# A change to a kernel

A Trainium2 kernel in raw Bass. Each change is traced through the code before it is run; then its result is given, and at the end why.

## The inputs

From the reference program:

~~~python
kernel_name = 'mk_flamingo_gated_d1_seqx_r4_173a1c'
~~~

The reference program's inputs, by name, type and shape:

~~~text
x: float32 [2, 1024, 256]
ctx_1024: float32 [2, 154, 256]
mask_BxS2_bf1: bool [2, 154]
g_xattn: float32 [1]
g_ffn: float32 [1]
L0_xattn_Wq: float32 [256, 256]
L0_xattn_bq: float32 [256]
L0_xattn_Wk: float32 [256, 256]
L0_xattn_bk: float32 [256]
L0_xattn_Wv: float32 [256, 256]
L0_xattn_bv: float32 [256]
L0_xattn_Wo: float32 [256, 256]
L0_xattn_bo: float32 [256]
L0_ffn_Wg: float32 [256, 8]
L0_ffn_W1: float32 [8, 256, 1024]
L0_ffn_b1: float32 [8, 1024]
L0_ffn_W2: float32 [8, 1024, 256]
L0_ffn_b2: float32 [8, 256]
~~~

## The kernel

This version passes the check below. Parts that the changes do not touch are left out, as marked.

~~~python
from contextlib import ExitStack
import concourse.bass as bass
import numpy as np
from concourse import mybir
P = 128
F32, F16, I32, U8 = mybir.dt.float32, mybir.dt.float16, mybir.dt.int32, mybir.dt.uint8
ALU = mybir.AluOpType
ACT = mybir.ActivationFunctionType
AX_X = mybir.AxisListType.X
N_HEADS = 16
TOP_K = 2
EPS = 1e-5
RSQRT_MAGIC = 0x5F3759DF
MASKED = -10000.0
TILES_PER_UNIT = 2
def build(nc, x, ctx, mask, g_xattn, g_ffn, wq, bq, wk, bk, wv, bv, wo, bo, wg, w1, b1, w2, b2, out):
    B, L, D = x.shape
    S = ctx.shape[1]
    E = wg.shape[1]
    F = w1.shape[2]
    N = B * L
    T = N // P
    HD = D // N_HEADS
    KC = D // P
    NPAIR = N_HEADS // 2
    UT = TILES_PER_UNIT * P
    U = N // UT
    UNITS_PER_BATCH = L // UT
    S2 = S - P
    SP = P + 32
    FC = F // P
    NT = (N * TOP_K + E * (P - 1)) // P
    TAB = NT + 2
    W_CHUNK = 1024
    W_SCALE = 64.0
    PLACES = 8
    LOOP = (NT - 5) // 2
    assert NT % 2 == 1
    assert D == 256 and HD == 16 and 0 < S2 <= 32 and E == 8
    ROW_ONE = 96
    ROW_MAX = 97
    ROWS = ROW_MAX + N_HEADS
    SCORE_SCALE = 1.0 / float(np.sqrt(HD))
    MASK_ADDEND = MASKED / SCORE_SCALE
    x_t = x.rearrange("b l d -> (b l) d").rearrange("(t p) d -> p t d", p=P)
    out_t = out[0:N, :].rearrange("(t p) d -> p t d", p=P)
    xn2_dram = nc.dram_tensor("xn2_scratch", [N, D], F32).ap()
    xn2_t = xn2_dram.rearrange("(t p) d -> p t d", p=P)
    es = ExitStack()
    with es:
        def sb(name, shape, dt=F32):
            return es.enter_context(nc.sbuf_tensor(name, shape, dt))
        def sem(name):
            return es.enter_context(nc.semaphore(name))
        X = sb("X", [P, T, D])
# ... lines 56 to 61 left out
        Z = sb("Z", [P, T, E])
# ... lines 63 to 66 left out
        with ExitStack() as es_setup:
# ... lines 68 to 71 left out
            WT_kv = sb("WT_kv", [P, 2, KC, D])
            ctxT = sb("ctxT", [P, KC, B, SP])
            ctxT_late = sb("ctxT_late", [P, KC, B, 4, SP - P])
            b1_nat = sb("b1_nat", [E * FC, P])
            bias_k, bias_v, bias_v_pad = sb("bias_k", [P, KC]), sb("bias_v", [P, D]), sb("bias_v_pad", [P, D])
# ... lines 77 to 83 left out
        with ExitStack() as es_attn:
            outer, es = es, es_attn
            WT_qo = sb("WT_qo", [P, 2, KC, D])
            kst = sb("kst", [P, B, NPAIR, 2, SP], F16)
            kst_late = sb("kst_late", [P, B, NPAIR, 2 * (SP - P)], F16)
            v_a = sb("v_a", [P, B, N_HEADS, HD + 1])
            v_b = sb("v_b", [P, B, 4, 4, HD + 1])
# ... lines 91 to 107 left out
            before = sb("before", [P, P], F16)
# ... lines 109 to 139 left out
        bank = [es.enter_context(nc.psum_tensor(f"bank{i}", [P, 512], F32)) for i in range(8)]
        XT_BANKS, Y_BANKS, H_BANKS = bank[4:6], bank[6:8], (bank[0:2], bank[2:4])
        INIT_BANKS = (bank[0], bank[1], bank[3], bank[6])
        S2_BANKS, PV_BANKS, A_BANK, Q_BANK, S1_BANKS = bank[0:2], bank[2:4], bank[4], bank[5], bank[6:8]
        x_loaded = [sem(f"x_loaded{u}") for u in range(U)]
        ctx_loaded, w_loaded, bias_loaded = sem("ctx_loaded"), sem("w_loaded"), sem("bias_loaded")
        zeroed, consts_made, select_made = sem("zeroed"), sem("consts_made"), sem("select_made")
        mask_row_made, tanh_made = sem("mask_row_made"), sem("tanh_made")
        setup_filled, setup_evac_act, setup_evac_dve = sem("setup_filled"), sem("setup_evac_act"), sem("setup_evac_dve")
        kv_filled, kv_made, kst_landed, kst_mid_landed, mask_made = sem("kv_filled"), sem("kv_made"), sem("kst_landed"), sem("kst_mid_landed"), sem("mask_made")
        v_made, ctx_late_made, kst_late_made = sem("v_made"), sem("ctx_late_made"), sem("kst_late_made")
        bo_gated = sem("bo_gated")
        dve_step = sem("dve_step")
        ln1_done, x_biased = sem("ln1_done"), sem("x_biased")
        a_filled, a_evac, q_filled, q_high, q_free = sem("a_filled"), sem("a_evac"), sem("q_filled"), sem("q_high"), sem("q_free")
        qst_landed = [sem(f"qst_landed{i}") for i in range(3)]
        max_landed = [sem(f"max_landed{i}") for i in range(3)]
        s1_filled, rowmax_done, negmax_done = sem("s1_filled"), sem("rowmax_done"), sem("negmax_done")
        s2_filled, exp_done, pv_done, attn_normed = sem("s2_filled"), sem("exp_done"), sem("pv_done"), sem("attn_normed")
        x2_done, ln2_done = sem("x2_done"), sem("ln2_done")
        xn2_stored = sem("xn2_stored")
        consts2_made = sem("consts2_made")
        w_staged, w_used, w_ready = [sem("w_staged0"), sem("w_staged1")], sem("w_used"), sem("w_ready")
        w_high = sem("w_high")
        exp_z_made, chosen_made, comb_made = sem("exp_z_made"), sem("chosen_made"), sem("comb_made")
        ranked, combT_filled, combT_made = sem("ranked"), sem("combT_filled"), sem("combT_made")
        at_place_made, tab_filled, tables_made = sem("at_place_made"), sem("tab_filled"), sem("tables_made")
        init_filled, init_added, init_stored = sem("init_filled"), sem("init_added"), sem("init_stored")
        cols_made, gather_issued, scatter_issued = sem("cols_made"), sem("gather_issued"), sem("scatter_issued")
        gathered = [sem("gathered0"), sem("gathered1")]
        xt_filled, xh_made, xl_made = sem("xt_filled"), sem("xh_made"), sem("xl_made")
        h_filled, gelu_done, hh_made, hl_made = sem("h_filled"), sem("gelu_done"), sem("hh_made"), sem("hl_made")
        y_filled, y_half_made, y_made, scattered = sem("y_filled"), sem("y_half_made"), sem("y_made"), sem("scattered")
        ITEMS = NPAIR + 2
        MAX_ITEMS = 3
        FRAMES = range(-2, U + 1)
        def live(u):
            return 0 <= u < U
        A_USES = [(k, u + d) for u in FRAMES for k, d in (("xT", 2), ("attnT", -1), ("maxT", 1), ("xn2T", -1)) if live(u + d)]
        Q_USES = [(k, u + d) for u in FRAMES for k, d in (("q", 2), ("wo", -1), ("logits", -1)) if live(u + d)]
        a_nth = {use: n + 1 for n, use in enumerate(A_USES)}
        q_nth = {use: n + 1 for n, use in enumerate(Q_USES)}
        QST_PER_USE, MAX_PER_USE = 12 * 16, 2 * 16
        KST_LANDED, KST_MID_LANDED = 16 * 8 * 2 * KC, 16 * 8 * KC
        def item_heads(i):
            return ("pair", i if i < 4 else i - 1) if i % 5 != 4 else ("late", i // 5)
        chunks = [(w1[e, k * P:(k + 1) * P, :], W1H, W1L, (e * KC + k) * F) for e in range(E) for k in range(KC)]
        chunks += [(w2[e, k * P:(k + 4) * P, :].rearrange("(c p) d -> p c d", p=P), W2[:, 0, :], W2[:, 1, :], (e * FC + k) * D)
                   for e in range(E) for k in range(0, FC, 4)]
        W_SLOTS = {u: tuple(range(2 * (u + 3), ITEMS)) if u < 0 else (1, 2, 3, 4, 6, 7) for u in FRAMES}
        w_steps = [(u, i) for u in FRAMES for i in W_SLOTS[u]]
        assert len(w_steps) >= 2 * len(chunks)
        first_chunk = {u + 2: w_steps.index((u, W_SLOTS[u][0])) // 2 for u in FRAMES if live(u + 2)}
        bias_at = {n: u for u, n in first_chunk.items()}
        def stack_keys(engine, grp, src, c, landed):
            for r in range(8):
                row = 32 * grp + 16 * (r % 2)
                engine.dma_start(kst[row:row + 16, :, 4 * c + r // 2, r % 2, 0:S],
                                 src[16 * r:16 * r + 16, c, :].rearrange("p (b s) -> p b s", b=B)).then_inc(landed, 16)
        block = es.enter_context(nc.Block())
        @block.sync
        def _(sp):
            sp.dma_start(ctx_a[:, :, :], ctx[:, 0:P, :].rearrange("b s d -> s b d")).then_inc(ctx_loaded, 16)
            sp.dma_start(ctx_b[:, :, :], ctx[:, P:S, :].rearrange("b s d -> s b d")).then_inc(ctx_loaded, 16)
            for u in range(2):
                sp.dma_start(X[:, 2 * u:2 * u + 2, :], x_t[:, 2 * u:2 * u + 2, :]).then_inc(x_loaded[u], 16)
            for n, w in enumerate((wq, wk, wv, wo)):
                sp.dma_start(W_nat[:, n, :, :], w.rearrange("(c p) d -> p c d", p=P)).then_inc(w_loaded, 16)
            for u in range(2, U):
                sp.dma_start(X[:, 2 * u:2 * u + 2, :], x_t[:, 2 * u:2 * u + 2, :]).then_inc(x_loaded[u], 16)
            sp.wait_ge(zeroed, 2)
            for c in range(KC):
                for grp, src in ((0, kh), (2, kl)):
                    sp.wait_ge(kv_made, 2 * c + grp // 2 + 1)
                    stack_keys(sp, grp, src, c, kst_landed)
            for u in FRAMES:
                if live(u + 2):
                    v = u + 2
                    if v >= 3:
                        sp.wait_ge(s2_filled, ITEMS * (v - 2))
                    sp.wait_ge(q_high, v + 1)
                    for grp in (0, 2):
                        for r in range(4):
                            sp.dma_start(qst[v % 3][32 * grp:32 * grp + 32, r:NPAIR:4, :],
                                         qh[32 * r:32 * r + 32, :, :]).then_inc(qst_landed[v % 3], 16)
                    sp.wait_ge(q_free, q_nth["q", v])
                    for r in range(4):
                        sp.dma_start(qst[v % 3][32:64, r:NPAIR:4, :],
                                     ql[32 * r:32 * r + 32, :, :]).then_inc(qst_landed[v % 3], 16)
                if live(u + 1):
# ... lines 230 to 236 left out
                    v = u - 1
                    sp.wait_ge(ln2_done, v + 1)
                    sp.dma_start(xn2_t[:, 2 * v:2 * v + 2, :], xn2[:, :, :]).then_inc(xn2_stored, 16)
            for q in range(4):
                sp.wait_ge(init_added, 2 * q + 2)
                sp.dma_start(out_t[:, 4 * q:4 * q + 4, :], X[:, 4 * q:4 * q + 4, :]).then_inc(init_stored, 16)
            sp.dma_start(out[N:N + P, :], X[:, 0, :]).then_inc(init_stored, 16)
            sp.wait_ge(init_stored, 16 * 5)
        @block.gpsimd
        def _(pool):
            nc.gpsimd.memset(kst[:, 0, :, :, :], 0.0).then_inc(zeroed, 1)
            nc.gpsimd.memset(kst[:, 1, :, :, :], 0.0).then_inc(zeroed, 1)
            nc.gpsimd.memset(ident[:, :], 0.0).then_inc(zeroed, 1)
            nc.gpsimd.memset(pad_mask[:, :], 1.0).then_inc(zeroed, 1)
            pool.wait_ge(zeroed, 4)
            nc.gpsimd.affine_select(out=ident[:, :], in_=ident[:, :], compare_op=ALU.not_equal, fill=1.0, base=0,
                                    pattern=[[-1, P]], channel_multiplier=1).then_inc(consts_made, 1)
            for j in range(4):
                pool.wait_ge(consts_made, j + 1)
                part = pad_mask[32 * j:32 * j + 32, :]
                nc.gpsimd.affine_select(out=part, in_=part, compare_op=ALU.is_ge, fill=0.0, base=S2 - 1,
                                        pattern=[[0, 1]], channel_multiplier=-1).then_inc(consts_made, 1)
            pool.wait_ge(consts_made, 5)
            for b in range(B):
                if b:
                    pool.wait_ge(select_made, b)
                sel = kst[ROW_ONE:ROW_ONE + 32, b, :, :, 0:S].rearrange("p n a s -> p (n a) s")
                nc.gpsimd.affine_select(out=sel, in_=sel, compare_op=ALU.not_equal, fill=1.0, base=-1,
                                        pattern=[[-1, N_HEADS], [0, S]], channel_multiplier=1).then_inc(select_made, 1)
            def load(n):
                src = chunks[n][0]
                dst = W_stage[n % 2][:, :]
                if len(src.shape) == 3:
                    dst = dst.rearrange("p (c d) -> p c d", c=4)
                pool.dma_start(dst, src).then_inc(w_staged[n % 2], 16)
            load(0)
            load(1)
            for c in range(KC):
                pool.wait_ge(kv_made, 2 * c + 1)
                stack_keys(pool, 1, kh, c, kst_mid_landed)
            pool.wait_ge(bo_gated, 1)
            for n, (_, high, low, at) in enumerate(chunks):
                stage = W_stage[n % 2]
                if n in bias_at:
                    u = bias_at[n]
                    pool.wait_ge(ln1_done, u + 1)
                    nc.gpsimd.tensor_tensor(X[:, 2 * u:2 * u + 2, :], X[:, 2 * u:2 * u + 2, :],
                                            bias_o[:, :].unsqueeze(1).broadcast_to([P, 2, D]), ALU.add).then_inc(x_biased, 1)
                pool.wait_ge(w_high, n + 1)
                if n == E * KC:
                    pool.wait_ge(kst_late_made, 1)
                nc.gpsimd.tensor_tensor(low[:, at:at + W_CHUNK], stage[:, :], high[:, at:at + W_CHUNK], ALU.subtract).then_inc(w_ready, 1)
                if n + 2 < len(chunks):
                    pool.wait_ge(w_ready, n + 1)
                    load(n + 2)
            pool.wait_ge(q_free, len(Q_USES))
            pool.wait_ge(xn2_stored, 16 * U)
            nc.gpsimd.memset(ones[:, :], 1.0).then_inc(consts2_made, 1)
            nc.gpsimd.memset(before[:, :], 1.0).then_inc(consts2_made, 1)
            nc.gpsimd.memset(lower[:, :, :], 1.0).then_inc(consts2_made, 1)
            pool.wait_ge(consts2_made, 3)
            nc.gpsimd.affine_select(out=before[:, :], in_=before[:, :], compare_op=ALU.is_gt, fill=0.0, base=0,
                                    pattern=[[1, P]], channel_multiplier=-1).then_inc(consts2_made, 1)
            nc.gpsimd.affine_select(out=lower[:, :, :], in_=lower[:, :, :], compare_op=ALU.is_gt, fill=0.0, base=0,
                                    pattern=[[1, E], [-1, E]], channel_multiplier=0).then_inc(consts2_made, 1)
            exact = dict(allow_small_or_imprecise_dtypes=True)
            nc.gpsimd.iota(iota_slot[:, :], pattern=[[1, P]], base=0, channel_multiplier=0, **exact).then_inc(consts2_made, 1)
            nc.gpsimd.iota(iota_tile[:, :], pattern=[[1, TAB]], base=0, channel_multiplier=0, **exact).then_inc(consts2_made, 1)
            nc.gpsimd.iota(token_no[:, :], pattern=[[0, TOP_K], [P, T]], base=1, channel_multiplier=1, **exact).then_inc(consts2_made, 1)
            nc.gpsimd.iota(spare_row[:, :], pattern=[[0, 1]], base=N + 1, channel_multiplier=1, **exact).then_inc(consts2_made, 1)
            def gather(t, par):
                pool.wait_ge(cols_made, t + 1)
                pool.sem_inc(gather_issued, 1)
                nc.gpsimd.indirect_dma_start(out=xg[par][:, :], out_offset=None, in_=xn2_dram,
                                             in_offset=bass.IndirectOffsetOnAxis(ap=gather_col[par][:, 0:1], axis=0)
                                             ).then_inc(gathered[par], 16)
            def scatter(t, par, first=False):
                pool.wait_ge(y_made, t + 1)
                if not first:
                    pool.wait_ge(scattered, 16 * t)
                pool.sem_inc(scatter_issued, 1)
                nc.gpsimd.indirect_dma_start(out=out, out_offset=bass.IndirectOffsetOnAxis(ap=scatter_col[par][:, 0:1], axis=0),
                                             in_=y_sb[par][:, :], in_offset=None, compute_op=ALU.add).then_inc(scattered, 16)
            gather(0, 0)
            gather(1, 1)
            for t in range(2, 5):
                pool.wait_ge(xt_filled, t - 1)
                gather(t, t % 2)
            pool.wait_ge(init_stored, 16 * 5)
            def two_tiles(t, first=False):
                for d in range(2):
                    pool.wait_ge(xt_filled, t + (d + 3))
                    gather(t + (d + 4), 1 - d)
                    scatter(t + (d - 1), d, first=first and d == 0)
            two_tiles(1, first=True)
            with pool.Fori(0, LOOP) as pair:
                two_tiles(pair * 2 + 3)
            for t in range(NT - 3, NT):
                scatter(t, t % 2)
            pool.wait_ge(scattered, 16 * NT)
            for par in range(2):
                pool.wait_ge(gathered[par], 16 * ((TAB + 1 - par) // 2))
        BIAS_DMAS = 10
        @block.scalar
        def _(act):
# ... lines 342 to 354 left out
            for n in (0, 2, 4, 6):
                act.wait_ge(setup_filled, n + 1)
                if n == 0:
                    ins = nc.scalar.activation(ctxT[:, :, 0, 0:S], bank[0][:, 0:KC * SP].rearrange("p (c s) -> p c s", c=KC)[:, :, 0:S], ACT.Copy)
                elif n == 6:
                    ins = nc.scalar.activation(b1T[:, :], bank[6][:, 0:E * FC], ACT.Copy)
                else:
                    ins = nc.scalar.activation({2: WT_kv[:, 0, :, :], 4: WT_qo[:, 0, :, :]}[n].rearrange("p c d -> p (c d)"), bank[n][:, :], ACT.Copy)
                ins.then_inc(setup_evac_act, 1)
            act.wait_ge(select_made, 2)
            act.wait_ge(mask_made, 1)
            for b in range(B):
                nc.scalar.activation(kst[ROW_ONE:ROW_ONE + 1, b, :, :, 0:S].rearrange("p n a s -> p (n a) s"),
                                     mask_f[ROW_ONE:ROW_ONE + 1, b * S:(b + 1) * S].unsqueeze(1).broadcast_to([1, N_HEADS, S]),
                                     ACT.Copy, scale=-MASK_ADDEND, bias=MASK_ADDEND).then_inc(mask_row_made, 1)
            def weights_high(n, part):
                _, high, _, at = chunks[n]
                stage = W_stage[n % 2]
                if part == 0:
                    act.wait_ge(w_staged[n % 2], 16 * (n // 2 + 1))
                    nc.scalar.activation(high[:, at:at + W_CHUNK], stage[:, :], ACT.Copy, scale=W_SCALE)
                else:
                    nc.scalar.activation(stage[:, :], stage[:, :], ACT.Copy, scale=W_SCALE).then_inc(w_high, 1)
            for u in FRAMES:
                for i in range(ITEMS):
                    if live(u):
                        g = ITEMS * u + i
                        act.wait_ge(s2_filled, g + 1)
                        if g >= 3:
                            act.wait_ge(pv_done, g - 2)
                        nc.scalar.activation(probs[:, g % 3, :, :].rearrange("p a t -> p (a t)"), S2_BANKS[g % 2][:, :],
                                             ACT.Exp, scale=SCORE_SCALE).then_inc(exp_done, 1)
                    if i == 0 and live(u + 2):
                        v = u + 2
                        act.wait_ge(a_filled, a_nth["xT", v])
                        if v >= 1:
                            act.wait_ge(q_filled, q_nth["q", v - 1])
                        nc.scalar.activation(xnT[:, :, :].rearrange("p c t -> p (c t)"), A_BANK[:, :], ACT.Copy).then_inc(a_evac, 1)
                    if i == 2 and live(u - 1):
                        v = u - 1
                        act.wait_ge(a_filled, a_nth["attnT", v])
                        if v >= 1:
                            act.wait_ge(q_filled, q_nth["wo", v - 1])
                        nc.scalar.activation(attnT[:, :, :, :].rearrange("p j c t -> p (j c t)"), A_BANK[:, :], ACT.Copy).then_inc(a_evac, 1)
                    if i == 1 and live(u + 2):
                        v = u + 2
                        act.wait_ge(q_filled, q_nth["q", v])
# ... lines 402 to 405 left out
                        ins.then_inc(q_high, 1)
                    if i == 6 and live(u + 1):
                        v = u + 1
                        act.wait_ge(a_filled, a_nth["maxT", v])
                        if v >= 1:
                            act.wait_ge(max_landed[(v - 1) % 3], MAX_PER_USE * ((v - 1) // 3 + 1))
                        nc.scalar.activation(negmaxT[:, :], A_BANK[0:2 * N_HEADS, 0:P], ACT.Copy).then_inc(a_evac, 1)
                    if i in W_SLOTS[u]:
                        n, part = divmod(w_steps.index((u, i)), 2)
                        if n < len(chunks):
                            weights_high(n, part)
                    if i == 8 and live(u - 1):
                        v = u - 1
                        act.wait_ge(a_filled, a_nth["xn2T", v])
# ... lines 420 to 428 left out
            def to_high(t, par):
                act.wait_ge(xt_filled, t + 1)
                nc.scalar.activation(xh[par][:, :], XT_BANKS[par][:, 0:KC * P], ACT.Copy).then_inc(xh_made, 1)
            def gelu(t, par, warm=True):
                column = act.value_load(bias_col[0:1, bass.ds(t, 1)], min_val=0, max_val=(E - 1) * FC)
                if warm:
                    act.wait_ge(hl_made, 2 * t - 2)
                for half in range(2):
                    act.wait_ge(h_filled, 2 * t + half + 1)
                    for m in range(FC // 2 * half, FC // 2 * (half + 1)):
                        ins = nc.scalar.activation(h32[par][:, m * P:(m + 1) * P], H_BANKS[par][half][:, m % 4 * P:(m % 4 + 1) * P],
                                                   ACT.Gelu_apprx_tanh, scale=1.0 / W_SCALE, bias=b1T[:, bass.ds(column + m, 1)])
                    ins.then_inc(gelu_done, 1)
# ... lines 442 to 447 left out
            def two_tiles(t):
                to_high(t + 2, 1)
                gelu(t + 1, 0)
                to_high(t + 3, 0)
                gelu(t + 2, 1)
# ... lines 453 to 457 left out
        def _(dve):
            steps = [0]
            def step(ins):
                steps[0] += 1
                ins.then_inc(dve_step, 1)
                dve.wait_ge(dve_step, steps[0])
            for i in range(3):
                nc.vector.memset(qst[i][ROW_ONE:ROW_ONE + 1, :, :], 1.0)
            nc.vector.memset(ctxT[:, :, :, S:SP], 0.0)
            nc.vector.memset(v_a[:, :, :, :], 1.0)
            step(nc.vector.memset(v_b[:, :, :, :, :], 0.0))
# ... lines 469 to 472 left out
            dve.wait_ge(bias_loaded, 16 * BIAS_DMAS)
            nc.vector.tensor_copy(mask_f[:, :], mask_u8[:, :]).then_inc(mask_made, 1)
            nc.vector.tensor_scalar(bias_v_pad[:, :], bias_v[:, :], pad_mask[:, 0:1], None, ALU.mult)
            dve.wait_ge(tanh_made, 1)
            nc.vector.tensor_scalar(bias_o[:, :], bias_o[:, :], tanh_g[:, 0:1], None, ALU.mult).then_inc(bo_gated, 1)
            for n in (1, 3, 5):
                dve.wait_ge(setup_filled, n + 1)
                if n == 1:
                    ins = nc.vector.tensor_copy(ctxT[:, :, 1, 0:S], bank[1][:, 0:KC * SP].rearrange("p (c s) -> p c s", c=KC)[:, :, 0:S])
                else:
                    ins = nc.vector.tensor_copy({3: WT_kv[:, 1, :, :], 5: WT_qo[:, 1, :, :]}[n].rearrange("p c d -> p (c d)"), bank[n][:, :])
                ins.then_inc(setup_evac_dve, 1)
            dve.wait_ge(setup_evac_act, 1)
            dve.wait_ge(setup_evac_dve, 1)
            nc.vector.tensor_copy(ctxT_late[:, :, :, :, :].rearrange("p k b j s -> p (k b) j s"),
                                  ctxT[:, :, :, P:SP].rearrange("p k b s -> p (k b) s").unsqueeze(2).broadcast_to([P, KC * B, 4, SP - P])
                                  ).then_inc(ctx_late_made, 1)
            dve.wait_ge(mask_made, 1)
            for c in range(KC):
                dve.wait_ge(kv_filled, c + 1)
                step(nc.vector.scalar_tensor_tensor(out=kf[:, c, :], in0=bank[c][:, 0:B * S], scalar=bias_k[:, c:c + 1],
                                                    in1=mask_f[:, :], op0=ALU.add, op1=ALU.mult))
                nc.vector.tensor_copy(kh[:, c, :], kf[:, c, :]).then_inc(kv_made, 1)
                dve.wait_ge(kv_made, 2 * c + 1)
                nc.vector.tensor_tensor(kl[:, c, :], kf[:, c, :], kh[:, c, :], ALU.subtract).then_inc(kv_made, 1)
            dve.wait_ge(kv_filled, 3)
            nc.vector.tensor_tensor(v_a[:, :, :, 0:HD], bank[2][:, :].rearrange("p (b h d) -> p b h d", b=B, h=N_HEADS),
                                    bias_v[:, :].rearrange("p (h d) -> p h d", h=N_HEADS).unsqueeze(1).broadcast_to([P, B, N_HEADS, HD]),
                                    ALU.add).then_inc(v_made, 1)
            dve.wait_ge(kv_filled, 4)
            for b in range(B):
                for j in range(4):
                    rows = slice(32 * j, 32 * j + 32)
                    ins = nc.vector.scalar_tensor_tensor(
                        out=v_b[rows, b, :, j, 0:HD],
                        in0=bank[3][rows, b * D:(b + 1) * D].rearrange("p (q j d) -> p q j d", q=4, j=4)[:, :, j, :],
                        scalar=pad_mask[rows, 0:1],
                        in1=bias_v_pad[rows, :].rearrange("p (q j d) -> p q j d", q=4, j=4)[:, :, j, :],
                        op0=ALU.mult, op1=ALU.add)
            ins.then_inc(v_made, 1)
            dve.wait_ge(kst_landed, KST_LANDED)
            dve.wait_ge(kst_mid_landed, KST_MID_LANDED)
            dve.wait_ge(mask_row_made, B)
            nc.vector.tensor_copy(kst_late[:, :, :, :].rearrange("p b n (a s) -> p (b n a) s", a=2),
                                  kst[:, :, :, :, P:SP].rearrange("p b n a s -> p (b n a) s")).then_inc(kst_late_made, 1)
            def row_stats(src, n, stats, mv, var, rstd, newton, half_bits):
                for j in range(n):
                    ins = nc.vector.bn_stats(stats[:, j, :], src[:, j, :])
                step(ins)
                for j in range(n):
                    ins = nc.vector.bn_aggr(mv[:, j, :], stats[:, j, :])
                step(ins)
                step(nc.vector.tensor_scalar(var[:, :], mv[:, :, 1], EPS, None, ALU.add))
                step(nc.vector.tensor_scalar(half_bits[:, :], var[:, :].bitcast(I32), 1, None, ALU.logical_shift_right))
                nc.vector.tensor_scalar(var[:, :], var[:, :], -0.5, None, ALU.mult)
                step(nc.vector.tensor_scalar(rstd[:, :].bitcast(I32), half_bits[:, :], -1, RSQRT_MAGIC, ALU.mult, ALU.add))
                for _ in range(3):
                    step(nc.vector.tensor_tensor(newton[:, :], rstd[:, :], rstd[:, :], ALU.mult))
                    step(nc.vector.tensor_tensor(newton[:, :], newton[:, :], var[:, :], ALU.mult))
                    step(nc.vector.scalar_tensor_tensor(out=rstd[:, :], in0=newton[:, :], scalar=1.5, in1=rstd[:, :], op0=ALU.add, op1=ALU.mult))
            def normalise(dst, src, mv, rstd):
                for j in range(2):
                    ins = nc.vector.tensor_scalar(dst[:, j, :], src[:, j, :], mv[:, j, 0:1], rstd[:, j:j + 1], ALU.subtract, ALU.mult)
                return ins
            def layernorm1(v):
                if v >= 1:
                    dve.wait_ge(a_filled, a_nth["xT", v - 1])
                normalise(xn, X[:, 2 * v:2 * v + 2, :], mv1[:, 2 * v:2 * v + 2, :], rstd1[:, 2 * v:2 * v + 2]).then_inc(ln1_done, 1)
            for u in range(U):
                dve.wait_ge(x_loaded[u], 16)
            row_stats(X, T, stats1, mv1, var1, rstd1, newton1, half_bits1)
            layernorm1(0)
            for u in FRAMES:
                for i in range(ITEMS):
                    if i == 0 and live(u - 1):
                        v = u - 1
                        dve.wait_ge(pv_done, ITEMS * (v + 1))
                        if v >= 1:
                            dve.wait_ge(a_filled, a_nth["attnT", v - 1])
                        pv = [PV_BANKS[j][:, 0:N_HEADS * (HD + 1)].rearrange("p (h d) -> p h d", h=N_HEADS) for j in range(2)]
                        for j in range(2):
                            ins = nc.vector.reciprocal(recip[:, j, :].unsqueeze(2), pv[j][:, :, HD:HD + 1])
                        step(ins)
                        for j in range(2):
                            nc.vector.tensor_tensor(attn[:, j, :].rearrange("p (h d) -> p h d", h=N_HEADS), pv[j][:, :, 0:HD],
                                                    recip[:, j, :].unsqueeze(2).broadcast_to([P, N_HEADS, HD]),
                                                    ALU.mult).then_inc(attn_normed, 1)
                    if live(u + 1):
                        for n in range(MAX_ITEMS * i, min(MAX_ITEMS * (i + 1), 2 * NPAIR)):
                            g = 2 * NPAIR * (u + 1) + n
                            dve.wait_ge(s1_filled, g + 1)
                            nc.vector.reduce_max(rowmax[:, 2 * n:2 * n + 2],
                                                 S1_BANKS[g % 2][:, 0:2 * S].rearrange("p (a s) -> p a s", a=2),
                                                 AX_X).then_inc(rowmax_done, 1)
                    if i == 2 and live(u + 2):
                        v = u + 2
                        dve.wait_ge(q_high, v + 1)
                        if v >= 1:
                            dve.wait_ge(qst_landed[(v - 1) % 3], QST_PER_USE * ((v - 1) // 3 + 1))
                        for c in range(KC):
                            ins = nc.vector.scalar_tensor_tensor(out=ql[:, c, :], in0=Q_BANK[:, c * UT:(c + 1) * UT], scalar=bias_q[:, c:c + 1],
                                                                 in1=qh[:, c, :], op0=ALU.add, op1=ALU.subtract)
                        ins.then_inc(q_free, 1)
                    if i == 4 and live(u - 1):
                        v = u - 1
                        dve.wait_ge(q_filled, q_nth["wo", v])
                        dve.wait_ge(x_biased, v + 1)
                        unit = X[:, 2 * v:2 * v + 2, :].rearrange("p j d -> p (j d)")
                        nc.vector.scalar_tensor_tensor(out=unit, in0=Q_BANK[:, :], scalar=tanh_g[:, 0:1], in1=unit,
                                                       op0=ALU.mult, op1=ALU.add).then_inc(q_free, 1)
                    if i == 5 and live(u + 1):
                        v = u + 1
                        dve.wait_ge(rowmax_done, 2 * NPAIR * (v + 1))
                        if v >= 1:
                            dve.wait_ge(a_filled, a_nth["maxT", v - 1])
                        nc.vector.tensor_scalar(negmax[:, :], rowmax[:, :], -1.0, None, ALU.mult).then_inc(negmax_done, 1)
                    if i == 5 and live(u - 1):
                        v = u - 1
                        dve.wait_ge(q_free, q_nth["wo", v])
                        if v >= 1:
                            dve.wait_ge(xn2_stored, 16 * v)
                            dve.wait_ge(a_filled, a_nth["xn2T", v - 1])
                        unit = X[:, 2 * v:2 * v + 2, :]
                        row_stats(unit, 2, stats, mv, var, rstd, newton, half_bits)
                        normalise(xn2, unit, mv, rstd).then_inc(ln2_done, 1)
                    if i == 7 and live(u + 3):
                        layernorm1(u + 3)
                    if i == 9 and live(u - 1):
                        v = u - 1
                        dve.wait_ge(q_filled, q_nth["logits", v])
                        nc.vector.tensor_copy(Z[:, 2 * v:2 * v + 2, :].rearrange("p j e -> p (j e)"), Q_BANK[:, 0:2 * E]).then_inc(q_free, 1)
            dve.wait_ge(exp_z_made, 1)
            step(nc.vector.tensor_scalar(exp_z[:, :, :], exp_z[:, :, :], 1.0, None, ALU.add))
            step(nc.vector.reciprocal(sig[:, :, :], exp_z[:, :, :]))
            mine = sig[:, :, :].unsqueeze(3).broadcast_to([P, T, E, E])
            other = sig[:, :, :].unsqueeze(2).broadcast_to([P, T, E, E])
            nc.vector.tensor_tensor(ahead[:, :, :, :], other, mine, ALU.is_gt)
            step(nc.vector.tensor_tensor(tie[:, :, :, :], other, mine, ALU.is_equal))
            dve.wait_ge(consts2_made, 9)
            flat = "p t a b -> p t (a b)"
            step(nc.vector.tensor_tensor(tie[:, :, :, :].rearrange(flat), tie[:, :, :, :].rearrange(flat),
                                         lower[:, :, :].rearrange("p a b -> p (a b)").unsqueeze(1).broadcast_to([P, T, E * E]), ALU.mult))
            step(nc.vector.tensor_tensor(ahead[:, :, :, :].rearrange(flat), ahead[:, :, :, :].rearrange(flat), tie[:, :, :, :].rearrange(flat), ALU.add))
            step(nc.vector.reduce_sum(rank[:, :], ahead[:, :, :, :].rearrange("p t a b -> p (t a) b"), AX_X))
            nc.vector.tensor_scalar(chosen16[:, :], rank[:, :], float(TOP_K), None, ALU.is_lt).then_inc(chosen_made, 1)
            for k in range(TOP_K):
                nc.vector.tensor_scalar(chosen[:, k, :], rank[:, :], float(k), None, ALU.is_equal)
            dve.wait_ge(chosen_made, 1)
            nc.vector.tensor_tensor(combine[:, :, :].rearrange("p t e -> p (t e)"), sig[:, :, :].rearrange("p t e -> p (t e)"),
                                    chosen16[:, :], ALU.mult).then_inc(comb_made, 1)
            dve.wait_ge(ranked, 2)
            nc.vector.memset(no_add[:, :], 0.0)
            step(nc.vector.tensor_scalar(n_int[:, :], bank[1][:, 0:E], float(P - 1), None, ALU.add))
            step(nc.vector.tensor_scalar(n_int[:, :], n_int[:, :], 7, None, ALU.logical_shift_right))
            step(nc.vector.tensor_copy(n_tiles[:, :], n_int[:, :]))
            step(nc.vector.tensor_tensor_scan(out=tile_end[:, :], data0=n_tiles[:, :], data1=no_add[:, :], initial=0.0, op0=ALU.add, op1=ALU.add))
            step(nc.vector.tensor_tensor(tile_base[:, :], tile_end[:, :], n_tiles[:, :], ALU.subtract))
            step(nc.vector.tensor_scalar(tile_base[:, :], tile_base[:, :], float(P), None, ALU.mult))
            step(nc.vector.tensor_tensor(slot_e[:, :].rearrange("p (t e) -> p t e", e=E), bank[0][:, 0:T * E].rearrange("p (t e) -> p t e", e=E),
                                         tile_base[:, :].unsqueeze(1).broadcast_to([P, T, E]), ALU.add))
            for src, dst in ((slot_e[:, :], slot), (sig[:, :, :].rearrange("p t e -> p (t e)"), gate)):
                step(nc.vector.tensor_tensor(picked[:, :, :], chosen[:, :, :], src.unsqueeze(1).broadcast_to([P, TOP_K, T * E]), ALU.mult))
                step(nc.vector.reduce_sum(dst[:, :], picked[:, :, :].rearrange("p k (t e) -> p (k t) e", e=E), AX_X))
            step(nc.vector.tensor_copy(slot_i[:, :], slot[:, :]))
            nc.vector.tensor_scalar(tile_i[:, :], slot_i[:, :], 7, None, ALU.logical_shift_right)
            step(nc.vector.tensor_scalar(place_i[:, :], slot_i[:, :], P - 1, None, ALU.bitwise_and))
            nc.vector.tensor_copy(tile_f[:, :], tile_i[:, :])
            step(nc.vector.tensor_copy(place_f[:, :], place_i[:, :]))
            M = TOP_K * T
# ... lines 642 to 660 left out
            def cols(t, par, warm=True):
                if warm:
                    dve.wait_ge(scattered, 16 * (t - 1))
                nc.vector.tensor_copy(scatter_col[par][:, :], scatter_tab[:, bass.ds(t, 1)])
            def gather_cols(t, par, wait):
                if wait is not None:
                    dve.wait_ge(gathered[par], wait)
                nc.vector.tensor_copy(gather_col[par][:, :], gather_tab[:, bass.ds(t, 1)]).then_inc(cols_made, 1)
            def to_low(t, par):
                dve.wait_ge(xh_made, t + 1)
                nc.vector.tensor_tensor(xl[par][:, :], XT_BANKS[par][:, 0:KC * P], xh[par][:, :], ALU.subtract).then_inc(xl_made, 1)
            def split_h(t, par, half, warm=True):
                cut = slice(FC // 2 * P * half, FC // 2 * P * (half + 1))
                dve.wait_ge(gelu_done, 2 * t + half + 1)
                if warm and half == 0:
                    dve.wait_ge(y_filled, t - 1)
                nc.vector.tensor_copy(hh[par][:, cut], h32[par][:, cut]).then_inc(hh_made, 1)
                dve.wait_ge(hh_made, 2 * t + half + 1)
                nc.vector.tensor_tensor(hl[par][:, cut], h32[par][:, cut], hh[par][:, cut], ALU.subtract).then_inc(hl_made, 1)
            def weigh_y(t, par, warm=True):
                dve.wait_ge(y_filled, t + 1)
                cols(t, par, warm)
                gate = gate_tab[:, bass.ds(t, 1)]
                nc.vector.tensor_scalar(y_sb[par][:, :], Y_BANKS[par][:, 0:D], gate, None, ALU.mult).then_inc(y_half_made, 1)
                dve.wait_ge(y_half_made, t + 1)
                nc.vector.scalar_tensor_tensor(out=y_sb[par][:, :], in0=Y_BANKS[par][:, D:2 * D], scalar=gate, in1=y_sb[par][:, :],
                                               op0=ALU.mult, op1=ALU.add).then_inc(y_made, 1)
# ... lines 688 to 704 left out
            def iteration(t, par, wait, warm=True):
                weigh_y(t - 1, 1 - par, warm=warm)
                gather_cols(t + 4, par, wait)
                split_h(t, par, 1)
                to_low(t + 2, par)
                split_h(t + 1, 1 - par, 0)
            def two_tiles(t, first=False):
                iteration(t, 1, 8 * (t + 1) + 16, warm=not first)
                iteration(t + 1, 0, 8 * (t + 1) + 32, warm=not first)
# ... lines 714 to 723 left out
        def _(pe):
            pe.wait_ge(consts_made, 1)
            pe.wait_ge(ctx_loaded, 32)
            for b in range(B):
                for c in range(KC):
                    nc.tensor.transpose(bank[b][:, c * SP:c * SP + P], ctx_a[:, b, c * P:(c + 1) * P], ident[:, :])
                    ins = nc.tensor.transpose(bank[b][:, c * SP + P:c * SP + S], ctx_b[:, b, c * P:(c + 1) * P], ident[0:S2, 0:S2])
                ins.then_inc(setup_filled, 1)
            pe.wait_ge(w_loaded, 64)
# ... lines 733 to 756 left out
            def a_use(kind, v):
                n = a_nth[kind, v]
                if n >= 2:
                    pe.wait_ge(a_evac, n - 1)
            def q_use(kind, v):
                n = q_nth[kind, v]
                if n >= 2:
                    pe.wait_ge(q_free, n - 1)
            def softmax_v(g):
                u, i = divmod(g, ITEMS)
                kind, n = item_heads(i)
                b = u // UNITS_PER_BATCH
                pe.wait_ge(exp_done, g + 1)
                if i == 0:
                    if u >= 1:
                        pe.wait_ge(attn_normed, 2 * u)
                    else:
                        pe.wait_ge(v_made, 2)
                for j in range(2):
                    for a in range(2):
                        lhs = probs[:, g % 3, a, j * P:(j + 1) * P]
                        if kind == "pair":
                            h = 2 * n + a
                            dst, rhs = PV_BANKS[j][:, h * (HD + 1):(h + 1) * (HD + 1)], v_a[:, b, h, :]
                        else:
                            q = 2 * n + a
                            dst, rhs = PV_BANKS[j][:, 4 * q * (HD + 1):4 * (q + 1) * (HD + 1)], v_b[:, b, q, :, :].rearrange("p j d -> p (j d)")
                        ins = nc.tensor.matmul(dst, lhs, rhs, start=(i == 0 and a == 0), stop=(kind == "late"), skip_group_check=True)
                ins.then_inc(pv_done, 1)
            def max_scores(v, n):
# ... lines 787 to 789 left out
                if n == 0:
                    pe.wait_ge(qst_landed[v % 3], QST_PER_USE * (v // 3 + 1))
                    if v == 0:
                        pe.wait_ge(kst_landed, KST_LANDED)
                        pe.wait_ge(kst_mid_landed, KST_MID_LANDED)
                        pe.wait_ge(mask_row_made, B)
                if g >= 2:
                    pe.wait_ge(rowmax_done, g - 1)
                nc.tensor.matmul(S1_BANKS[g % 2][:, 0:2 * S].rearrange("p (a s) -> p a s", a=2), qst[v % 3][0:ROW_MAX, p, j * P:(j + 1) * P],
                                 kst[0:ROW_MAX, b, p, :, 0:S], start=True, stop=True).then_inc(s1_filled, 1)
            for u in FRAMES:
                for i in range(ITEMS):
                    if i == 0 and live(u - 1):
                        softmax_v(ITEMS * u - 1)
                    if live(u):
                        g = ITEMS * u + i
                        b = u // UNITS_PER_BATCH
                        kind, n = item_heads(i)
# ... lines 808 to 811 left out
                        if g == 4:
                            pe.wait_ge(kst_late_made, 1)
                        dst = S2_BANKS[g % 2]
                        if kind == "pair":
                            for a in range(2):
                                ins = nc.tensor.matmul(dst[:, a * UT:(a + 1) * UT], kst[0:ROWS, b, n, a, 0:P], qst[u % 3][0:ROWS, n, :],
                                                       start=True, stop=True)
                        else:
                            for p in range(4 * n, 4 * n + 4):
                                half, q = p % 2, (p // 2) % 2
                                ins = nc.tensor.matmul(dst[64 * half:64 * half + 64, q * UT:(q + 1) * UT], kst_late[0:ROWS, b, p, :],
                                                       qst[u % 3][0:ROWS, p, :], start=True, stop=True)
                        ins.then_inc(s2_filled, 1)
                    n = MAX_ITEMS * i
                    if live(u + 1):
                        for m in range(n, min(n + 2, 2 * NPAIR)):
                            max_scores(u + 1, m)
                    if i >= 1 and live(u):
                        softmax_v(ITEMS * u + i - 1)
                    if live(u + 1):
                        for m in range(n + 2, min(n + MAX_ITEMS, 2 * NPAIR)):
                            max_scores(u + 1, m)
                    if i == 0 and live(u + 2):
                        v = u + 2
                        a_use("xT", v)
# ... lines 837 to 840 left out
                        ins.then_inc(a_filled, 1)
                    if i == 1 and live(u + 2):
                        v = u + 2
                        q_use("q", v)
# ... lines 845 to 848 left out
                        ins.then_inc(q_filled, 1)
                    if i == 2 and live(u - 1):
                        v = u - 1
                        a_use("attnT", v)
# ... lines 853 to 856 left out
                        ins.then_inc(a_filled, 1)
                    if i == 3 and live(u - 1):
                        v = u - 1
                        q_use("wo", v)
# ... lines 861 to 864 left out
                        ins.then_inc(q_filled, 1)
                    if i == 6 and live(u + 1):
                        v = u + 1
                        a_use("maxT", v)
                        pe.wait_ge(negmax_done, v + 1)
                        nc.tensor.transpose(A_BANK[0:2 * N_HEADS, 0:P], negmax[:, :], ident[:, :]).then_inc(a_filled, 1)
                    if i == 8 and live(u - 1):
                        v = u - 1
                        a_use("xn2T", v)
# ... lines 874 to 877 left out
                        ins.then_inc(a_filled, 1)
                    if i == 9 and live(u - 1):
                        v = u - 1
                        q_use("logits", v)
# ... lines 882 to 913 left out
            def turn(t, par, nth, warm=True):
                pe.wait_ge(gathered[par], nth)
                if warm:
                    pe.wait_ge(xl_made, t - 1)
                for c in range(KC):
                    ins = nc.tensor.transpose(XT_BANKS[par][:, c * P:(c + 1) * P], xg[par][:, c * P:(c + 1) * P], ident[:, :])
                ins.then_inc(xt_filled, 1)
            def weights_of(t):
                return pe.value_load(weight_col[0:1, bass.ds(t, 1)], min_val=0, max_val=(E - 1) * KC * F)
            def layer1(t, par, m, base, warm=True):
                half = m // (FC // 2)
                if warm and m % (FC // 2) == 0:
                    pe.wait_ge(gelu_done, 2 * t + half - 3)
                dst = H_BANKS[par][half][:, m % 4 * P:(m % 4 + 1) * P]
# ... lines 928 to 936 left out
            def layer2(t, par, m, base, warm=True):
                if warm and m == 0:
                    pe.wait_ge(y_made, t - 1)
                if m % (FC // 2) == 0:
                    pe.wait_ge(hl_made, 2 * t + m // (FC // 2) + 1)
                cut = slice(m * P, (m + 1) * P)
                both = W2[:, :, bass.ds(base + m * D, D)]
                nc.tensor.matmul(Y_BANKS[par][:, :].rearrange("p (v d) -> p v d", v=2), hh[par][:, cut], both,
                                 start=(m == 0), stop=(m == FC - 1), skip_group_check=True)
                ins = nc.tensor.matmul(Y_BANKS[par][:, 0:D], hl[par][:, cut], both[:, 0, :], start=False, stop=(m == FC - 1), skip_group_check=True)
                if m == FC - 1:
                    ins.then_inc(y_filled, 1)
            def both_layers(t, par, base, next_base, warm1=True, warm2=True):
                pe.wait_ge(xl_made, t + 2)
                for m in range(FC):
                    layer1(t + 1, 1 - par, m, next_base, warm=warm1)
                    layer2(t, par, m, base, warm=warm2)
# ... lines 954 to 964 left out
            def two_tiles(t, base, first=False):
                turn(t + 2, 1, 8 * (t + 1) + 16)
                next_base = weights_of(t + 1)
                both_layers(t, 1, base, next_base, warm2=not first)
                turn(t + 3, 0, 8 * (t + 1) + 32)
                last_base = weights_of(t + 2)
                both_layers(t + 1, 0, next_base, last_base)
                pe.reg_mov(weights_carried, last_base)
# ... lines 973 to 979 left out
_INS = ["x", "ctx_1024", "mask_BxS2_bf1", "g_xattn", "g_ffn", "L0_xattn_Wq", "L0_xattn_bq", "L0_xattn_Wk", "L0_xattn_bk",
        "L0_xattn_Wv", "L0_xattn_bv", "L0_xattn_Wo", "L0_xattn_bo", "L0_ffn_Wg", "L0_ffn_W1", "L0_ffn_b1", "L0_ffn_W2", "L0_ffn_b2"]
def kernel(**inputs):
# ... lines 983 to 988 left out
    for name in _INS:
# ... lines 990 to 993 left out
        args.append(nc.dram_tensor(f"in_{name}", a.shape, _mybir.dt.from_np(a.dtype), kind="ExternalInput").ap())
    B, L, D = inputs["x"].shape
    args.append(nc.dram_tensor("out_rows", (B * L + P, D), _mybir.dt.float32, kind="ExternalOutput").ap())
# ... lines 997 to 1000 left out
~~~

## The check

Each version is built for the chip and then run in the instruction-level simulator with its race detector on. The run must end, and the outputs must be finite and agree with the reference within bounds. A version can fail by a data race, a semaphore race, a deadlock, NaN or inf, wrong values, a read of memory that it has not written, or a refusal by the build. The simulator fills memory that was never written with NaN and refuses most reads of bytes that still belong to an earlier tile.

## Change 1, to the kernel above

~~~diff
--- before.py
+++ after.py
@@ -186,7 +186,7 @@
         chunks = [(w1[e, k * P:(k + 1) * P, :], W1H, W1L, (e * KC + k) * F) for e in range(E) for k in range(KC)]
         chunks += [(w2[e, k * P:(k + 4) * P, :].rearrange("(c p) d -> p c d", p=P), W2[:, 0, :], W2[:, 1, :], (e * FC + k) * D)
                    for e in range(E) for k in range(0, FC, 4)]
-        W_SLOTS = {u: tuple(range(2 * (u + 3), ITEMS)) if u < 0 else (1, 2, 3, 4, 6, 7) for u in FRAMES}
+        W_SLOTS = {u: tuple(range(2 * (u + 3), ITEMS)) if u < 0 else (2, 3, 5, 6, 7, 9) for u in FRAMES}
         w_steps = [(u, i) for u in FRAMES for i in W_SLOTS[u]]
         assert len(w_steps) >= 2 * len(chunks)
         first_chunk = {u + 2: w_steps.index((u, W_SLOTS[u][0])) // 2 for u in FRAMES if live(u + 2)}
@@ -274,6 +274,7 @@
             for c in range(KC):
                 pool.wait_ge(kv_made, 2 * c + 1)
                 stack_keys(pool, 1, kh, c, kst_mid_landed)
+            pool.wait_ge(select_made, B)
             pool.wait_ge(bo_gated, 1)
             for n, (_, high, low, at) in enumerate(chunks):
                 stage = W_stage[n % 2]
@@ -510,11 +511,6 @@
                         in1=bias_v_pad[rows, :].rearrange("p (q j d) -> p q j d", q=4, j=4)[:, :, j, :],
                         op0=ALU.mult, op1=ALU.add)
             ins.then_inc(v_made, 1)
-            dve.wait_ge(kst_landed, KST_LANDED)
-            dve.wait_ge(kst_mid_landed, KST_MID_LANDED)
-            dve.wait_ge(mask_row_made, B)
-            nc.vector.tensor_copy(kst_late[:, :, :, :].rearrange("p b n (a s) -> p (b n a) s", a=2),
-                                  kst[:, :, :, :, P:SP].rearrange("p b n a s -> p (b n a) s")).then_inc(kst_late_made, 1)
             def row_stats(src, n, stats, mv, var, rstd, newton, half_bits):
                 for j in range(n):
                     ins = nc.vector.bn_stats(stats[:, j, :], src[:, j, :])
@@ -597,6 +593,12 @@
                         normalise(xn2, unit, mv, rstd).then_inc(ln2_done, 1)
                     if i == 7 and live(u + 3):
                         layernorm1(u + 3)
+                    if i == 9 and u == FRAMES[0]:
+                        dve.wait_ge(kst_landed, KST_LANDED)
+                        dve.wait_ge(kst_mid_landed, KST_MID_LANDED)
+                        dve.wait_ge(mask_row_made, B)
+                        nc.vector.tensor_copy(kst_late[:, :, :, :].rearrange("p b n (a s) -> p (b n a) s", a=2),
+                                              kst[:, :, :, :, P:SP].rearrange("p b n a s -> p (b n a) s")).then_inc(kst_late_made, 1)
                     if i == 9 and live(u - 1):
                         v = u - 1
                         dve.wait_ge(q_filled, q_nth["logits", v])
~~~

### Trace

**Step 1. The diff, hunk by hunk.**
- `W_SLOTS` for u >= 0 goes from (1, 2, 3, 4, 6, 7) to (2, 3, 5, 6, 7, 9). It moves ACT's `weights_high` steps (`W_stage`, `W1H`/`W2`, `w_staged`, `w_high`).
- Pool gains `pool.wait_ge(select_made, B)` before `bo_gated`.
- DVE loses, after `v_made`, three waits (`kst_landed`, `kst_mid_landed`, `mask_row_made`) and the copy `kst` to `kst_late`.
- DVE gains the same four lines at `i == 9 and u == FRAMES[0]`, after `layernorm1(1)`.

**Step 2. Sizes.** `kst[:, 0]` and `kst[:, 1]` give B = 2. Four stores of four tiles give T = 16, so U = 8 and frames run from -2 to 8. W1 chunks are F wide with W_CHUNK = 1024, so F = 1024, FC = 8. There are 16 + 16 = 32 chunks, needing 64 steps.

**Step 3. Does the slot table keep its indices?** Frame -2 has slots 2..9 (8), frame -1 has 4..9 (6), and nine frames have 6 each: 68 >= 64. Starts are step 0, 8, 14, 20, ..., 44 for frame 5. All are even, so `first_chunk` stays 0, 4, 7, 10, ..., 22 for units 0..7. The count per frame did not change, so `bias_at` is the same. The pairs of a frame are (2,3), (5,6), (7,9), and none splits across frames.

**Step 4. Can the later slots starve anyone?** Unit v's bias add on Pool sits at `first_chunk[v]`, before that chunk's `w_high` wait. It needs earlier chunks only, which ACT finishes by frame v-3. DVE waits `x_biased >= v + 1` in frame v+1 at i = 4. For v = 2 that is chunk 7, whose predecessors end in frame -1, against DVE frame 3. The other way, Pool waits `ln1_done >= v + 1`, which DVE raises in frame v-3 at i = 7 (v = 0 before the loop). Last chunk: step 62 and 63 fall in frame 8, slots 2 and 3. Its `w_staged[1]` target is 16*16, from `load(31)` after `w_ready` 30. ACT frame 8 does not wait on it elsewhere. No cycle.

**Step 5. Are the staging accesses still ordered?** Part 0 reads `stage`, part 1 rescales it in place on the same strict FIFO engine and raises `w_high`; Pool subtracts after `w_high >= n + 1`, and reloads after `w_ready >= n + 1`. The pair (7,9) only puts the i = 8 work between its two parts, and no line of that work prints a write to `stage` (lines 420 to 428 are left out). The chain does not depend on the slot number.

**Step 6. The new Pool wait.** `select_made` gets one increment per b from Pool's own `affine_select`, two in all, issued earlier on this queue. The second one waits for `select_made >= 1`, which the first meets. The value reaches 2 and is never cleared, so the wait ends. It restores an order that previously came round through `mask_row_made`, DVE and `ln1_done`.

**Step 7. Can the moved copy block?** By frame -2, i = 9, DVE has passed `q_high >= 1` at i = 2 and `a_filled` for xT 0 at i = 7. `kst_landed` needs 16*8*2*2 = 512 from SP's 32 DMAs, which precede SP's frame loop and wait only for `zeroed` and `kv_made` up to 4. `kst_mid_landed` needs 256 from Pool's 16 DMAs, before the chunk loop. `mask_row_made` needs 2 from ACT, before its frame loop. All three are upstream of frames. Frame -2 does no scores (`live(-1)` is false). PE frame -1 runs `max_scores(0, ...)`, which waits for the `kst` signals and not for `kst_late_made`. No deadlock.

**Step 8. Readers of `kst_late`.** PE's first late item is i = 4, and `if g == 4: pe.wait_ge(kst_late_made, 1)` guards it, in frame 0. Pool waits for it again at n = 16. Before PE's wait at g = 4, no printed line reads `kst_late`. The copied `kst` rows are complete: zero memset, landed keys, selector rows, mask row. PE may read `kst` at the same time, which is read against read. The operands are those of the removed instruction, f16 SBUF to SBUF, legal on DVE.

**Step 9. Which orders went with the removed waits?** Formerly `ln1_done >= 1` implied landed keys, completed selects and, through ACT's queue order, all four `setup_evac_act` evacuations. Now it implies less.
- W2 space: Pool's first W2 write is chunk 16, with the explicit `kst_late_made` wait. ACT's first W2 write is step 32, frame 3, behind `s2_filled` values that follow PE's wait at g = 4.
- Scores: `max_scores` at n == 0 and v == 0 waits for `kst_landed`, `kst_mid_landed` and `mask_row_made`, which also covers bank 6, read by ACT's `b1T` evacuation.
- V: `softmax_v` waits for `v_made >= 2`.
- WT_qo: PE's q matmul must consume `xnT`, written by ACT after its n = 4 evacuation; DVE's n = 5 evacuation precedes `ln1_done` on DVE.

**Step 10. Bank 4, the remaining question.** xT of unit 0 goes into `A_BANK = bank[4]`, the first A use, so `a_use` adds no wait. ACT reads bank 4 for n = 4. The Trainium skill's PSUM page says two engines on one bank and quadrant collide even on disjoint bytes, so order is needed. DVE itself waits only for `setup_evac_act >= 1`. PE's setup after `w_loaded`, including its waits before K and V products, is in lines 733 to 756, left out, and the xT lines 837 to 840 are left out too. K needs `WT_kv[:, 0]`, so at least two ACT evacuations are awaited somewhere; whether the third is cannot be settled. No printed line shows a failure.

Pool's wait at n = 16 gives no hint on it. In the version before, Pool's chunk 0 already waited for `ln1_done`, which followed `kst_late_made`, making the wait at n = 16 redundant. It stays redundant with the copy in its new place: DVE raises `ln1_done` to 3 after the copy, and Pool waits for that at chunk 7.

**Step 11. DVE neighbours and SBUF reuse.** The copy now stands between `layernorm1(1)` (writes `xn`) and the first `reduce_max` of frame -1 (reads bank 6, writes `rowmax`): no shared bytes. `row_stats` now follows the `v_b` writes directly and reads `X`, guarded by `x_loaded`. Whether `xn` or the statistics share bytes with `kh` or `kl` depends on allocation lines left out. `kst` is written by Pool at the very start while the setup loads are in flight, which speaks against the attention buffers reusing live setup space.

**Step 12. Weighing.** Counts, targets and cycles come out even. The riskiest new access is PE's read of `kst_late` at g = 4, closed by `pe.wait_ge(kst_late_made, 1)`. The only open place is ACT's bank 4 read against the first xT transpose, a possible data race resting on unseen lines. The forecast is a pass, with a data race as the alternative.

Verdict before the run: it passes the check (chance of passing: 76 in 100).

### Result

The version passed the check.

## Why change 1 passed

A near version failed with a data race:

~~~text
RaceCondition: Serialization hazard (Pool instruction with Q7 core 0 reading SBUF partitions 96-111 then Pool instruction with Q7 core 6 reading SBUF partitions 96-111): the earlier instruction is Pool instruction #16 and engine Pool is only synchronized with Pool instructions through #15 when the current instruction issues; two Q7 cores both reading, or both writing, the same 16 SBUF partitions at the same time can corrupt data and hang the Pool engine (seen on trn2 hardware). Make the Pool engine wait for the earlier instruction's completion before it issues the current one.
Earlier instruction:
[cut]
~~~

From that version to this one:

~~~diff
--- before.py
+++ after.py
@@ -275,4 +275,5 @@
                 pool.wait_ge(kv_made, 2 * c + 1)
                 stack_keys(pool, 1, kh, c, kst_mid_landed)
+            pool.wait_ge(select_made, B)
             pool.wait_ge(bo_gated, 1)
             for n, (_, high, low, at) in enumerate(chunks):
~~~

The place that could most easily break is Pool's hand-over from the second `affine_select` on `kst[ROW_ONE:ROW_ONE + 32, b, ...]` to the full-height `tensor_tensor` work in the chunk loop. In the kernel before the change, unit 0's bias add waited for `ln1_done`. DVE reached `layernorm1(0)` only after `dve.wait_ge(mask_row_made, B)`, and ACT raised that after `act.wait_ge(select_made, 2)`. Moving the `kst_late` copy takes that wait out of the path to `ln1_done`.

The one line the near version lacks is `pool.wait_ge(select_made, B)`. Its message names a Pool instruction whose Q7 core 0 reads partitions 96-111, then one whose core 6 reads the same 16. With cores counted from the operand's start partition, the first starts at 96 and the second at 0. The pair is likely the b = 1 select and the first bias add on `X`; the cut message does not name them.

The deciding rule, two cores on the same 16 partitions at once, comes from the message. The Trainium skill's GPSIMD page supports it in part: consecutive Pool instructions are no barrier between cores. `select_made` reaches 2, so the added wait both ends and covers both selects.

The trace in hindsight. Step 6 decided it: "It restores an order that previously came round through `mask_row_made`, DVE and `ln1_done`" is the true path. It did not say which hazard that order prevents, the overlap of two Q7 cores, so the risk was only partly closed. Step 12 misplaces it at PE's read of `kst_late`.

One statement is false. Step 12 says "The only open place is ACT's bank 4 read"; others were open too, since step 5 rested on the unseen lines 420 to 428, step 11 left SBUF sharing of `xn` to unseen lines and step 9 rested the `WT_qo` order on an unseen q matmul. Step 10 also rested on left-out lines. Step 5 is incomplete where it says that the pair (7,9) "only puts the i = 8 work between its two parts": in a live frame the `ACT.Exp` of item 9 runs there too, but it writes `probs` and not `stage`, so the order holds. The pass settles these doubts for the simulator; no run on a chip is shown.

To carry over. When a wait is moved off one engine's path, list every engine that was ordered through it, and for Pool check whether neighbouring instructions with different start partitions put two Q7 cores on the same 16 partitions without a completion wait.
